# A change to a kernel

A Trainium2 kernel in Tile. Each change is traced through the code before it is run; then its result is given, and at the end why.

## The inputs

From the reference program:

~~~python
kernel_name = 'mk_perceiver_d2_seqx_r4_8e91da'
~~~

The reference program's inputs, by name, type and shape:

~~~text
x: float32 [32, 64, 256]
ctx_1024: float32 [32, 1601, 256]
mask_BxS2_ik0: int32 [32, 1601]
L0_xattn_wq: float32 [256, 256]
L0_xattn_bq: float32 [256]
L0_xattn_wk: float32 [256, 256]
L0_xattn_bk: float32 [256]
L0_xattn_wv: float32 [256, 256]
L0_xattn_bv: float32 [256]
L0_xattn_wo: float32 [256, 256]
L0_xattn_bo: float32 [256]
L0_attn_basis_q: float32 [32, 256]
L0_attn_phase_q: float32 [256, 32]
L0_attn_amp_q: float32 [256, 32]
L0_attn_basis_k: float32 [32, 256]
L0_attn_phase_k: float32 [256, 32]
L0_attn_amp_k: float32 [256, 32]
L0_attn_basis_v: float32 [32, 256]
L0_attn_phase_v: float32 [256, 32]
L0_attn_amp_v: float32 [256, 32]
L0_attn_basis_o: float32 [32, 256]
L0_attn_phase_o: float32 [256, 32]
L0_attn_amp_o: float32 [256, 32]
L0_ffn_Wg: float32 [256, 1]
L0_ffn_Wq: float32 [256, 256]
L0_ffn_Wk: float32 [256, 256]
L0_ffn_Wv: float32 [256, 256]
L0_ffn_Wo: float32 [256, 256]
L1_xattn_q_w: float32 [256, 256]
L1_xattn_q_b: float32 [256]
L1_xattn_k_w: float32 [256, 256]
L1_xattn_k_b: float32 [256]
L1_xattn_v_w: float32 [256, 256]
L1_xattn_v_b: float32 [256]
L1_attn_ln_gamma: float32 [256]
L1_attn_ln_beta: float32 [256]
L1_attn_w_qkv: float32 [256, 3072]
L1_attn_w_out: float32 [1024, 256]
L1_attn_log_temp: float32 [1]
L1_ffn_Wq: float32 [256, 512]
L1_ffn_bq: float32 [512]
L1_ffn_bn_gamma: float32 [64]
L1_ffn_bn_beta: float32 [64]
L1_ffn_sub_key0: float32 [32, 32]
L1_ffn_sub_key1: float32 [32, 32]
L1_ffn_expert_down: float32 [256, 256]
L1_ffn_expert_up: float32 [256, 256]
~~~

## The kernel

This version passes the check below. Parts that the changes do not touch are left out, as marked.

~~~python
import math
from contextlib import ExitStack
import concourse.bass as bass
import concourse.tile as tile
from concourse import bass_isa, mybir
from concourse._compat import with_exitstack
from concourse.masks import make_identity
F32 = mybir.dt.float32
F32R = mybir.dt.float32r
BF16 = mybir.dt.bfloat16
I32 = mybir.dt.int32
AF = mybir.ActivationFunctionType
ALU = mybir.AluOpType
AX = mybir.AxisListType
PSUM = bass.MemoryType.PSUM
DRAM = bass.MemoryType.DRAM
P = 128
NB, NQ, D = 32, 64, 256
NT = NB * NQ // P
NTOK = NB * NQ
NG = NB // 4
NK = 1601
NCH = (NK + P - 1) // P
NKP = NCH * P
NKE = NK + 1
KEYGROUPS = [(0, 3), (3, 3), (6, 3), (9, 2), (11, 2)]
KG = 3 * P
NATGROUPS = [(0, 401), (401, 400), (801, 400), (1201, 400)]
PARTS = (0, 0, 0, 1, 1, 2)
QPARTS = (0, 1, 2, 0, 1, 0)
NH = 32
INNER = 1024
MAGIC = 12582912.0
NEG = -1.0e30
def drain(steps):
    while True:
        try:
            next(steps)
        except StopIteration as end:
            return end.value
class Kernel:
    def __init__(self, ctx, tc, ins, out):
# ... lines 43 to 45 left out
        self.const = ctx.enter_context(tc.tile_pool(name="const", bufs=1))
        self.X = self.const.tile([P, NT, D], F32, tag="X", name="X")
        self.ident = self.const.tile([P, P], F32, tag="ident", name="ident")
        make_identity(nc, self.ident)
        self.identb = self.const.tile([P, P], BF16, tag="identb", name="identb")
        nc.vector.tensor_copy(self.identb, self.ident)
        self.mhalf = self.const.tile([P, 64], F32, tag="mhalf", name="mhalf")
        nc.gpsimd.memset(self.mhalf, -0.5)
        self.sc = ctx.enter_context(tc.tile_pool(name="sa1_sc", bufs=1))
        keep = ctx.enter_context(tc.tile_pool(name="keep", bufs=1, space=DRAM))
        self.hd = keep.tile([P, NT, D], F32, tag="hd", name="hd")
        self.wid = keep.tile([2, P, 3 * INNER], BF16, tag="wid", name="wid")
        self.wod = keep.tile([P, 8, D], BF16, tag="wod", name="wod")
        self.mh = self.const.tile([P, NT], F32, tag="mh", name="mh")
    def evac(self, dst, src):
        self.flip ^= 1
        if self.flip:
            self.nc.scalar.copy(dst, src)
        else:
            self.nc.vector.tensor_copy(dst, src)
    def load_natural(self, dst, src):
        self.nc.sync.dma_start(dst, src.rearrange("(n p) m -> p n m", p=P))
    def load_cols(self, pool, src, n, name):
        t = pool.tile([P, n], F32, tag=name, name=name)
        with self.nc.allow_non_contiguous_dma(reason="a bias, once"):
            self.nc.sync.dma_start(t, src.rearrange("(n p) -> p n", p=P))
        return t
    def load_row(self, pool, src, n, name):
        t = pool.tile([P, n], F32, tag=name, name=name)
        self.nc.sync.dma_start(t, src.unsqueeze(0).to_broadcast([P, n]))
        return t
    def load_weight(self, pool, name):
        w = pool.tile([P, 2, D], F32, tag=name, name=name)
        self.load_natural(w, self.ins[name])
        return w
    def load_weight_T(self, pool, ps, name):
        raw = pool.tile([P, 2, D], F32, tag="wraw", name=f"raw_{name}", bufs=2)
        self.load_natural(raw, self.ins[name])
        w = pool.tile([P, 2, D], F32, tag=name, name=name)
        for ic in range(2):
            tp = ps.tile([P, 512], F32, tag="mm", name=f"tp_{name}_{ic}")
            for oc in range(2):
                self.nc.tensor.transpose(
                    tp[:, oc * P : (oc + 1) * P], raw[:, oc, ic * P : (ic + 1) * P], self.ident
                )
            self.evac(w[:, ic, :], tp[:, :D])
        return w
    def inv_sqrt(self, pool, var, eps, name):
        nc = self.nc
        shape = list(var.shape)
        v = pool.tile(shape, F32, tag="isq_v", name=f"{name}_v")
        y = pool.tile(shape, F32, tag="isq_y", name=f"{name}_y")
        t = pool.tile(shape, F32, tag="isq_t", name=f"{name}_t")
# ... lines 99 to 106 left out
    def norm_stats(self, pool, src, name):
        nc = self.nc
        st = pool.tile([P, NT, 6], F32, tag="ln_st", name=f"{name}_st")
        mv = pool.tile([P, NT, 2], F32, tag="ln_mv", name=f"{name}_mv")
        for t in range(NT):
            nc.vector.bn_stats(st[:, t, :], src[:, t, :])
            nc.vector.bn_aggr(mv[:, t, :], st[:, t, :])
        return mv, self.inv_sqrt(pool, mv[:, :, 1], 1e-5, name)
    def layernorm_T(self, pool, ps, dst, name):
        nc = self.nc
        mv, rstd = self.norm_stats(pool, self.X, name)
        for g in range(4):
            xn = pool.tile([P, 4, D], F32, tag="ln_xn", name=f"{name}_xn{g}", bufs=2)
# ... lines 120 to 125 left out
            for cc in range(2):
                tp = ps.tile([P, 512], F32, tag="mm", name=f"{name}_tp{g}_{cc}")
# ... lines 128 to 132 left out
    def project(self, ps, w, xT, col, n, name):
        t = ps.tile([P, 512], F32, tag="mm", name=name)
        for cc in range(2):
            self.nc.tensor.matmul(
                t[:, :n], w[:, cc, col : col + P], xT[:, cc, :], start=(cc == 0), stop=(cc == 1)
            )
        return t
    def power(self, pool, v, name):
        nc = self.nc
        shape = list(v.shape)
        y = pool.tile(shape, F32, tag="rq_y", name=f"{name}_y")
        t = pool.tile(shape, F32, tag="rq_t", name=f"{name}_t")
        nc.gpsimd.tensor_tensor(y, v, self.mhalf[:, : shape[1]], ALU.pow)
        nc.gpsimd.tensor_tensor(t, y, y, ALU.mult)
        nc.gpsimd.tensor_tensor(t, t, v, ALU.mult)
        nc.gpsimd.tensor_scalar(t, t, -0.5, 1.5, ALU.mult, ALU.add)
        nc.gpsimd.tensor_tensor(y, y, t, ALU.mult)
        return y
    def rsqrt(self, pool, var, eps, name):
        v = pool.tile(list(var.shape), F32, tag="rq_v", name=f"{name}_v")
        self.nc.gpsimd.tensor_scalar(v, var, eps, None, ALU.add)
        return self.power(pool, v, name)
    def split_fp32r(self, pool, src, name, tag):
        nc = self.nc
        hi = pool.tile(list(src.shape), F32R, tag=f"{tag}_hi", name=f"{name}_hi")
        lo = pool.tile(list(src.shape), F32R, tag=f"{tag}_lo", name=f"{name}_lo")
        nc.vector.tensor_copy(hi, src)
        nc.vector.tensor_tensor(lo, src, hi.bitcast(F32), ALU.subtract)
        return hi, lo
    def cosine(self, pool, dst, ph, name, tags):
# ... lines 163 to 167 left out
        n = pool.tile(shape, F32, tag=tags[0], name=f"{name}_n")
        r = pool.tile(shape, F32, tag=tags[1], name=f"{name}_r")
# ... lines 170 to 177 left out
    WNAMES = (
# ... lines 179 to 181 left out
    def load_x(self, t, n):
        xin = self.ins["x"].rearrange("b q d -> (b q) d").rearrange("(t p) d -> p t d", p=P)
        self.nc.sync.dma_start(self.X[:, t : t + n, :], xin[:, t : t + n, :])
    def biases(self, wp, n, which):
        b = self.WNAMES[n][3]
        got = []
        for x in which:
            full = self.ins[b % x if n else b + x]
            if x == "v":
                got.append(self.load_row(wp, full, D, f"b{x}{n}"))
            else:
                got.append(self.load_cols(wp, full, 2, f"b{x}{n}"))
        return got
    def stream_setup(self, wp, bg, bank):
# ... lines 196 to 201 left out
        self.wT = wp.tile([P, D], F32, tag="wT", name="wT")
        self.woT = wp.tile([NH, D], F32, tag="woT", name="woT")
        self.basT = wp.tile([P, 2, P], F32, tag="basT", name="basT")
        ph = bg.tile([P, 2, 4 * NH], F32, tag="kz", name="ph")
        am = bg.tile([P, 2, 4 * NH], F32, tag="pT", name="am")
        bas = bg.tile([P, D], F32, tag="kT", name="bas")
# ... lines 208 to 215 left out
        self.own = wp.tile([P, 8], F32, tag="own", name="own")
# ... lines 217 to 219 left out
        self.blk = wp.tile([P, P], F32, tag="blk", name="blk")
# ... lines 221 to 223 left out
        self.blkb = wp.tile([P, P], BF16, tag="blkb", name="blkb")
        nc.vector.tensor_copy(self.blkb, self.blk)
        yield
        self.eye = wp.tile([P, NQ], F32, tag="eye", name="eye")
        nc.vector.tensor_tensor(self.eye, self.ident[:, :64], self.ident[:, 64:], ALU.add)
        tri = bg.tile([P, P], F32, tag="oT", name="tri")
# ... lines 230 to 234 left out
        self.tri = wp.tile([P, NQ], F32, tag="tri", name="tri64")
# ... lines 236 to 238 left out
        self.v2 = wp.tile([P, 4, 8, 32], F32, tag="v2", name="v2")
        nc.gpsimd.memset(self.v2, 0.0)
        nc.gpsimd.memset(self.v2[:, :, :, 16:17], 1.0)
        w = bg.tile([P, 2, 4 * NH], F32, tag="e", name="w_holo")
# ... lines 243 to 266 left out
        for c0 in (0, half):
            n = min(half, NK - c0)
            mi = bg.tile([NB, half], I32, tag="kz", name=f"mi{c0}")
# ... lines 270 to 272 left out
            mf = bg.tile([NB, half], BF16, tag="pT", name=f"mf{c0}")
# ... lines 274 to 276 left out
    def temperature(self):
        nc, sc = self.nc, self.sc
        lt = sc.tile([P, 1], F32, tag="lt", name="sa1_lt")
# ... lines 280 to 284 left out
        tr = sc.tile([P, 1], F32, tag="tr", name="sa1_tr")
        tg = sc.tile([P, 1], F32, tag="tg", name="sa1_tg")
# ... lines 287 to 295 left out
    def affine_grids(self, bg):
        nc = self.nc
        self.gb = []
        for i, x in enumerate(("gamma", "beta")):
# ... lines 300 to 305 left out
            m = self.sc.tile([P, 1], F32, tag="gb_m", name=f"sa1_{x}_m")
# ... lines 307 to 309 left out
            t = bg.tile([P, D], F32, tag="sp", name=f"sa1_{x}_t")
# ... lines 311 to 315 left out
    def weight_pieces(self, which):
        if which == "L1_attn_w_qkv":
            return [
                (self.ins[which][i * P : (i + 1) * P, c : c + 256], self.wid[i, :, c : c + 256])
                for i in range(2) for c in range(0, 3 * INNER, 256)
            ]
        return [
            (
                self.ins[which][i * P : (i + 1) * P, :], self.wod[:, i, :]
            )
            for i in range(8)
        ]
    def weight_max(self, bg, which, got):
        nc = self.nc
        for i, (src, _) in enumerate(self.weight_pieces(which)):
            shape = [P] + list(src.shape)[1:]
            w = bg.tile(shape, F32, tag="sp", name=f"{which}_a{i}")
# ... lines 333 to 340 left out
    def weight_grid(self, which, got):
        m = self.all_max(self.sc, got, f"{which}_am")
        yield
        yield
        self.wscale[which] = yield from self.grid_steps(self.sc, m, f"{which}_g")
        yield
    def weight_round(self, bg, which):
        nc = self.nc
        for i, (src, dst) in enumerate(self.weight_pieces(which)):
            shape = [P] + list(src.shape)[1:]
            w = bg.tile(shape, F32, tag="sp", name=f"{which}_b{i}")
# ... lines 352 to 354 left out
            r = bg.tile(shape, BF16, tag="spr", name=f"{which}_r{i}")
# ... lines 356 to 361 left out
    def twice_normed(self, small, bg, t):
        nc = self.nc
        h = bg.tile([P, D], F32, tag="sp", name=f"sa1_h{t}")
        for i, src in enumerate((self.X[:, t, :], h)):
            name = f"sa1_n{i}_{t}"
            st = small.tile([P, 2, 6], F32, tag="st", name=f"{name}_st")
            mv = small.tile([P, 2, 2], F32, tag="mv", name=f"{name}_mv")
# ... lines 369 to 383 left out
    def stream(self):
        nc, tc, ins = self.nc, self.tc, self.ins
        with ExitStack() as ctx:
            def pool(tag, bufs=1, **kw):
                return ctx.enter_context(tc.tile_pool(name=f"st_{tag}", bufs=bufs, **kw))
# ... lines 389 to 405 left out
            self.rows = dram.tile([NB, 3, NKP], BF16, tag="rows", name="rows")
            self.wscale = {}
            acc = ps_a.tile([P, 8, NQ], F32, tag="acc", name="acc")
            nc.vector.memset(acc, 0.0)
            def layer(b):
                return b // NB
            def nrows(b):
                return (96, 98) if layer(b) == 0 else (97, 99)
            banks = [0, 0]
            def bank(name):
                banks[0] += 1
                banks[1] ^= 1
                return ps_m.tile([P, 512], F32, tag=f"mm{banks[1]}", name=name)
            def normed(g, name):
                x = self.X[:, 2 * g : 2 * g + 2, :]
                st = small.tile([P, 2, 6], F32, tag="st", name=f"{name}_st{g}")
                mv = small.tile([P, 2, 2], F32, tag="mv", name=f"{name}_mv{g}")
# ... lines 423 to 428 left out
                xn = bg.tile([P, 2, D], F32, tag="xn", name=f"{name}_xn{g}")
# ... lines 430 to 442 left out
                xT = bg.tile([P, 2, 2 * P], F32, tag="xT", name=f"{name}_xT{g}")
# ... lines 444 to 446 left out
            def project(dst, w, xT, name):
                t = bank(name).rearrange("p (c n) -> p c n", c=2)
                for oc in range(2):
                    for cc in range(2):
                        nc.tensor.matmul(
                            t[:, oc, :], w[:, cc, oc * P : (oc + 1) * P], xT[:, cc, :],
                            start=(cc == 0), stop=(cc == 1),
                        )
                return t
            qsts = {}
            def queries(n, g):
# ... lines 458 to 462 left out
                qf = bg.tile([P, 2, 2 * P], F32, tag="qf", name=f"{name}_qf{g}")
# ... lines 464 to 469 left out
                qs = bg.tile([P, 3, 2, 2 * P], BF16, tag="e", name=f"{name}_qs{g}")
# ... lines 471 to 476 left out
                qd = dq.tile([3, D, 2 * P], BF16, tag="qd", name=f"{name}_qd{g}")
# ... lines 478 to 480 left out
                q = kq.tile([P, 16, 2 * P], BF16, tag="qst", name=f"{name}_qst{g}")
# ... lines 482 to 492 left out
            def heads_out(raw, name, f=""):
# ... lines 494 to 499 left out
                rs = small.tile([P, 16], F32, tag="rs", name=f"{name}_rc")
                nc.vector.reciprocal(rs, tp[:, :, 16])
                o = bg.tile([P, 16, 16], F32, tag=f + "o", name=f"{name}_o")
# ... lines 503 to 507 left out
            def flipped(o, name, f=""):
                tp = bank(f"{name}_oT").rearrange("p (c n) -> p c n", n=P)
                for c in range(2):
                    nc.tensor.transpose(tp[:, c, :], o[:, c * P : (c + 1) * P], self.ident)
                oT = bg.tile([P, 2, P], F32, tag=f + "oT", name=f"{name}_oTs")
                nc.scalar.copy(oT, tp[:, :2, :])
                yield
                return oT
            def finish(n, t):
                name = f"xa{n}_{t}"
                raw = bg.tile([P, 8, NQ], F32, tag="fraw", name=f"{name}_raw")
# ... lines 519 to 537 left out
            def attention(g, name, qT, kT, mask, out):
                def own_keys(t, c):
                    kz = bg.tile([P, 2, 8, NQ], F32, tag="kz", name=f"{name}_kz{g}_{t}_{c}")
                    for b in range(2):
                        nc.gpsimd.tensor_tensor(
                            kz[:, b],
                            kT[:, c, (2 * t + b) * NQ : (2 * t + b + 1) * NQ]
                            .unsqueeze(1).to_broadcast([P, 8, NQ]),
                            self.own.unsqueeze(2).to_broadcast([P, 8, NQ]), ALU.mult,
                        )
                        yield
                    return kz
                for t in range(2):
                    e = bg.tile([P, 2, 8, NQ], F32, tag="e", name=f"{name}_e{g}_{t}")
                    kz = yield from own_keys(t, 0)
                    for c in range(2):
                        sp = bank(f"{name}_s{g}_{t}_{c}").rearrange("p (h k) -> p h k", k=NQ)
                        if mask is not None:
                            nc.tensor.matmul(
                                sp, self.blkb,
                                mask[:, t, :].unsqueeze(1).to_broadcast([P, 8, NQ]),
                                start=True, stop=False,
                            )
# ... lines 561 to 567 left out
                        mx = small.tile([P, 8], F32, tag="mx8", name=f"{name}_mx{g}_{t}_{c}")
                        nc.vector.tensor_reduce(mx, sp, AX.X, ALU.max)
                        nc.vector.tensor_tensor(
                            e[:, c], sp, mx.unsqueeze(2).to_broadcast([P, 8, NQ]), ALU.subtract
                        )
                        yield
# ... lines 574 to 577 left out
                    pT = bg.tile([P, 8, P], F32, tag="pT", name=f"{name}_pT{g}_{t}")
# ... lines 579 to 599 left out
                    raw = bg.tile([P, 8, NQ], F32, tag="kz", name=f"{name}_raw{g}_{t}")
# ... lines 601 to 620 left out
            def self0(g):
# ... lines 622 to 628 left out
                rT = bg.tile([3 * NH, 2 * P], F32, tag="oT", name=f"sa0_rT{g}")
# ... lines 630 to 637 left out
                qT = bg.tile([P, 2, 2 * P], F32, tag="qf", name=f"sa0_qT{g}")
# ... lines 639 to 646 left out
                kT = bg.tile([P, 2, 2 * P], F32, tag="kT", name=f"sa0_kT{g}")
# ... lines 648 to 651 left out
                def out(t, oT):
# ... lines 653 to 658 left out
                    ro = bg.tile([NH, P], F32, tag="ro", name=f"sa0_rs{g}_{t}")
# ... lines 660 to 667 left out
            def ffn0(g):
# ... lines 669 to 676 left out
                def two(tag):
                    return small.tile([P, 2], F32, tag=f"ff_{tag}", name=f"ff0_{tag}{g}")
                def wide(tag, dt=F32):
                    return bg.tile([P, 2, NQ], dt, tag=f"ff_{tag}", name=f"ff0_{tag}{g}")
# ... lines 681 to 700 left out
                own, rank = two("own"), two("rank")
                eye2 = self.eye.unsqueeze(1).to_broadcast([P, 2, NQ])
                nc.vector.tensor_tensor(dg, row, eye2, ALU.mult)
                nc.vector.tensor_reduce(own, dg, AX.X, ALU.add)
                yield
                ob = own.unsqueeze(2).to_broadcast([P, 2, NQ])
                nc.vector.tensor_tensor(dg, row, ob, ALU.is_equal)
                nc.vector.tensor_tensor(
                    dg, dg, self.tri.unsqueeze(1).to_broadcast([P, 2, NQ]), ALU.mult
                )
                yield
# ... lines 712 to 726 left out
                qT = bg.tile([P, 2, 2 * P], F32, tag="qf", name=f"ff0_qT{g}")
# ... lines 728 to 730 left out
                kT = bg.tile([P, 2, 2 * P], F32, tag="kT", name=f"ff0_kT{g}")
# ... lines 732 to 736 left out
                def out(t, oT):
                    ao = bank(f"ff0_ao{g}_{t}")
                    for c in range(2):
                        nc.tensor.matmul(
                            ao[:, :D], oT[:, c, :], self.wff[3][:, c, :],
                            start=(c == 0), stop=(c == 1),
                        )
                    x = self.X[:, 2 * g + t, :]
                    nc.vector.scalar_tensor_tensor(
                        x, ao[:, :D], gsel[:, t : t + 1], x, ALU.mult, ALU.add
                    )
                    yield
                yield from attention(g, "ff0", qT, kT, mask, out)
            def load(b, g):
                c0, n = KEYGROUPS[g]
                raw = inp.tile([P, 2, KG], F32, tag="raw", name=f"raw{b}_{g}")
                nc.sync.dma_start(
                    raw[:, :, : n * P],
                    ins["ctx_1024"][b % NB, :, c0 * P : (c0 + n) * P].rearrange(
                        "(c p) n -> p c n", p=P
                    ),
                )
                return raw
            def split(b, g, raw):
                n = KEYGROUPS[g][1] * P
                hi = inp.tile([P, 2, KG], F32R, tag="chi", name=f"chi{b}_{g}")
                lo = inp.tile([P, 2, KG], F32R, tag="clo", name=f"clo{b}_{g}")
                nc.vector.tensor_copy(hi[:, :, :n], raw[:, :, :n])
                nc.gpsimd.tensor_tensor(
                    lo[:, :, :n], raw[:, :, :n], hi[:, :, :n].bitcast(F32), ALU.subtract
                )
                return hi, lo
            kds, vs, ksts = {}, {}, {}
            seq = [(b, g) for b in range(2 * NB) for g in range(len(KEYGROUPS))]
            def weight(n, x):
                raw = inp.tile([P, 2, D], F32, tag="raw", name=f"wraw{n}_{x}")
                self.load_natural(raw, ins[self.WNAMES[n][x]])
                return raw
            def cut(raw, n, x):
                return self.split_fp32r(wp, raw, f"w{n}_{x}", f"w{x}")
            def projections():
# ... lines 778 to 782 left out
                for i, (b, g) in enumerate(seq):
                    c0, n = KEYGROUPS[g]
                    k0 = c0 * P
                    m = min(n * P, NKE - k0)
                    if b % NB == 0 and g == 0:
                        parts[i + 1] = split(*seq[i + 1], raws.pop(i + 1))
                        if b == 0:
# ... lines 790 to 793 left out
                    if g == 0:
                        kds[b] = dkv.tile([3, D, NKP], BF16, tag="kd", name=f"kd{b}")
                        vs[b] = []
                    v = vp_.tile(
# ... lines 798 to 801 left out
                    if i + 2 < len(seq):
                        raws[i + 2] = load(*seq[i + 2])
                    if i + 1 < len(seq) and i + 1 in raws:
                        parts[i + 1] = split(*seq[i + 1], raws.pop(i + 1))
                    hi, lo = parts.pop(i)
                    ks = work.tile([P, 3, 2, KG], BF16, tag="ks", name=f"ks{b}_{g}")
                    r = work.tile([P, 2, KG], F32, tag="kr", name=f"kr{b}_{g}", bufs=1)
# ... lines 809 to 854 left out
            PER_BATCH = sum(
                12 * max(min(n * P, NKE - c0 * P), P) + 6 * D * n for c0, n in KEYGROUPS
            )
            def fetch(u):
                b, q4 = divmod(u, 4)
                first, NA = (1, 98) if layer(b) == 0 else (0, 99)
                k = kp_.tile([P, 4, NKE], BF16, tag="kst", name=f"kst{u}")
# ... lines 862 to 868 left out
                nc.sync.dma_start(
                    k[96:NA, :, :NK],
                    self.rows[b % NB, first:, :NK].unsqueeze(1).to_broadcast([NA - 96, 4, NK]),
                )
                ksts[u] = k
            def tokens(u):
                b, q4 = divmod(u, 4)
                return qsts[b // 4], 4 * q4, slice((b % 4) * NQ, (b % 4 + 1) * NQ)
            def maxima(u):
                q, h0, tok = tokens(u)
                k = ksts[u]
                NR, NA = nrows(u // 4)
                mx = small.tile([P, 2, 4], F32, tag="mx", name=f"mx{u}")
                mm = small.tile([P, 2, 3], BF16, tag="mm", name=f"mm{u}")
                nc.gpsimd.memset(mm[:, :, 0:1], 1.0)
                for p in range(2):
                    for g, (k0, n) in enumerate(NATGROUPS):
                        sp = ps_n.tile([P, 512], F32, tag="sp", name=f"sp{u}_{p}_{g}")
# ... lines 887 to 893 left out
                neg = small.tile([P, 2], F32, tag="neg", name=f"neg{u}")
# ... lines 895 to 898 left out
                rp = ps_t.tile([P, 512], F32, tag="tp", name=f"rp{u}")
# ... lines 900 to 909 left out
            def probabilities(u, i):
                q, h0, tok = tokens(u)
                k = ksts[u]
                NA = nrows(u // 4)[1]
                two = min(2, NCH - 2 * i)
                m = min(P, NK - 2 * i * P)
                sp = ps_t.tile([P, 2, 4, NQ], F32, tag="tp", name=f"tp{u}_{i}")
# ... lines 917 to 923 left out
                e = pt.tile([P, 2, 4, NQ], F32, tag="e", name=f"e{u}_{i}")
                nc.scalar.activation(e[:m, :two], sp[:m, :two], AF.Exp)
                return e
            def weighted(u, i, e):
                b, q4 = divmod(u, 4)
                slot = 2 * q4 + b % 2
                v = vs[b]
                for c in range(2 * i, min(2 * i + 2, NCH)):
                    m = min(P, NK - c * P)
                    for h in range(4):
                        nc.tensor.matmul(
                            acc[32 * h : 32 * h + 17, slot, :], v[c][:m, 4 * q4 + h, :],
                            e[:m, c - 2 * i, h, :], start=(c == 0), stop=(c == NCH - 1),
                        )
            NU = 2 * NB * 4
            proj = projections()
            made = [0]
            def keys_values(target, slack=0.0):
                while made[0] < target * PER_BATCH and (
                    banks[0] < 2 or made[0] < (target - slack) * PER_BATCH
                ):
                    got = next(proj, None)
                    if got is None:
                        return
                    made[0] += got
            ends, spare, groups, current = [], [], [], []
            def prepare():
                yield from self.affine_grids(bg)
                for which, n in (("L1_attn_w_qkv", 24), ("L1_attn_w_out", 8)):
                    got = self.sc.tile([P, n], F32, tag=f"wm{n}", name=f"{which}_m")
                    yield from self.weight_max(bg, which, got)
                    yield from self.weight_grid(which, got)
                    yield from self.weight_round(bg, which)
                yield from self.temperature()
            def end_step():
                for queue in (ends, spare):
                    while queue:
# ... lines 961 to 964 left out
                        if n == 1:
                            spare.append((2, t, self.twice_normed(small, bg, t)))
                        elif n == 0 and t % 2 == 1:
                            g = t // 2
                            groups.append((128 + 16 * g - 2, self0(g)))
                            groups.append((128 + 16 * g - 1, ffn0(g)))
            def group_step():
                while current or groups:
                    if not current:
                        groups.sort(key=lambda x: x[0])
                        current.append(groups.pop(0)[1])
                    if next(current[0], True) is None:
                        return
                    current.pop()
# ... lines 979 to 981 left out
            self.wq = wp.tile([P, 2, D], F32, tag="wq", name="wq")
            self.load_natural(self.wq, ins[self.WNAMES[0][0]])
            self.bq, self.bk, self.bv = self.biases(wp, 0, "q"), self.biases(wp, 0, "k"), []
            ones = bg.tile([NB, NKP], BF16, tag="e", name="ones")
# ... lines 986 to 998 left out
            LEAD = 1.5
# ... lines 1000 to 1005 left out
            for u in range(NU):
                b, q4 = divmod(u, 4)
                if u == 132:
                    spare.append((2, 0, prepare()))
                if u % 16 == 1 and u + 15 < NU:
                    groups.append((u + 15, queries(*divmod((u + 15) // 16, NG))))
                if u + 2 < NU and u + 2 not in ksts:
                    keys_values((u + 2) // 4 + 1)
                    fetch(u + 2)
                nat = maxima(u + 1) if u + 1 < NU else iter(())
                for i in range(4):
# ... lines 1017 to 1021 left out
                    for done in late:
                        weighted(*done)
                        if done[1] == 6 and done[0] % 8 == 7:
                            n, t = divmod(done[0] // 8, NT)
                            ends.append((n, t, finish(n, t)))
# ... lines 1027 to 1038 left out
            while ends or spare:
                end_step()
            assert not groups and not current
    def all_max(self, pool, cols, name):
        nc = self.nc
        part = pool.tile([P, 1], F32, tag="am_part", name=f"{name}_part")
        got = pool.tile([P, 1], F32, tag=name, name=name)
        nc.vector.tensor_reduce(part, cols, AX.X, ALU.max)
        nc.gpsimd.partition_all_reduce(got, part, P, bass_isa.ReduceOp.max)
        return got
    def grid_steps(self, pool, m, name):
        nc = self.nc
        m2 = pool.tile([P, 1], F32, tag="gr_m", name=f"{name}_m")
        f = pool.tile([P, 1], F32, tag="gr_f", name=f"{name}_f")
        c = pool.tile([P, 1], F32, tag="gr_c", name=f"{name}_c")
        s = pool.tile([P, 1], F32, tag=f"{name}_s", name=f"{name}_s")
        inv = pool.tile([P, 1], F32, tag=f"{name}_i", name=f"{name}_i")
# ... lines 1056 to 1066 left out
    def grid(self, pool, m, name):
        return drain(self.grid_steps(pool, m, name))
    def times(self, pool, a, b, name):
        t = pool.tile([P, 1], F32, tag=name, name=name)
        self.nc.vector.tensor_tensor(t, a, b, ALU.mult)
        return t
    def below(self, pool, k, name):
        c = pool.tile([P, 1], F32, tag=name, name=name)
        self.nc.vector.tensor_scalar(c, k, 1.0, 0.5, ALU.min, ALU.mult)
        self.nc.vector.tensor_scalar(c, c, -0.5, None, ALU.add)
        return c
    def exact_exp(self, pool, x, name):
        nc = self.nc
        n = pool.tile([P, 1], F32, tag="ex_n", name=f"{name}_n")
        r = pool.tile([P, 1], F32, tag="ex_r", name=f"{name}_r")
        p = pool.tile([P, 1], F32, tag="ex_p", name=f"{name}_p")
        e = pool.tile([P, 1], I32, tag="ex_e", name=f"{name}_e")
# ... lines 1084 to 1098 left out
    def l1_self(self, one, qk):
        nc, tc, sc = self.nc, self.tc, self.sc
        temp = self.temp
        with ExitStack() as ctx:
            keep = ctx.enter_context(tc.tile_pool(name="sa1_keep", bufs=1))
            small = ctx.enter_context(tc.tile_pool(name="sa1_small", bufs=2))
            psum = ctx.enter_context(tc.tile_pool(name="sa1_ps", bufs=1, space=PSUM))
            wout = keep.tile([P, 8, D], BF16, tag="wout", name="sa1_wout")
            v2 = keep.tile([P, NB, 512], BF16, tag="v2", name="sa1_v2")
            rz = keep.tile([P, NT, 2, 8], F32, tag="rz", name="sa1_rz")
            negb = keep.tile([P, P], BF16, tag="negb", name="sa1_negb")
            hw = ctx.enter_context(ExitStack())
            hwp = hw.enter_context(tc.tile_pool(name="sa1_hw", bufs=1, side="right"))
            hT = hwp.tile([P, 2, NTOK], BF16, tag="hT", name="sa1_hT")
            wi = hwp.tile([P, 2, 3 * INNER], BF16, tag="wi", name="sa1_wi")
            first = hw.enter_context(ExitStack())
            h_pool = first.enter_context(tc.tile_pool(name="sa1_h", bufs=1))
            ctx.enter_context(tc.manual_schedule())
            turns = {}
            def two(name, tags=(0, 1, 2, 3)):
                turns[tags] = turns.get(tags, -1) + 1
                tag = tags[turns[tags] % len(tags)]
                return psum.tile([P, 1024], F32, tag=f"ps{tag}", name=name)
            def whole(name, shape, dt=F32):
                return fl.tile(shape, dt, tag=name.split("@")[0], name=f"sa1_{name}")
            h = h_pool.tile([P, NT, D], F32, tag="h", name="sa1_h")
# ... lines 1125 to 1131 left out
            fl = first.enter_context(tc.tile_pool(name="sa1_hf", bufs=2))
            s_h, i_h = self.grid(sc, self.all_max(sc, self.mh, "sa1_mhm"), "sa1_gh")
            s_w, s_o = self.wscale["L1_attn_w_qkv"][0], self.wscale["L1_attn_w_out"][0]
            for g in range(4):
# ... lines 1136 to 1142 left out
                for cc in range(2):
                    for i in range(4):
# ... lines 1145 to 1150 left out
                        )
                dst = hT[:, :, g * 512 : (g + 1) * 512].rearrange("p c (i n) -> p c i n", n=P)
                nc.scalar.copy(dst[:, 0], tp[:, 0])
                nc.vector.tensor_copy(dst[:, 1], tp[:, 1])
            first.close()
            fl = hw.enter_context(tc.tile_pool(name="sa1_fl", bufs=3, side="right"))
            def qkv(n, name):
                t = two(f"{name}{n}").rearrange("p (i n) -> p i n", i=2)
                if n < 32:
                    oc, g = divmod(n, 2)
                    for cc in range(2):
                        for i in range(2):
                            k = (2 * g + i) * 512
                            nc.tensor.matmul(
                                t[:, i, :], wi[:, cc, oc * P : (oc + 1) * P],
                                hT[:, cc, k : k + 512], start=(cc == 0), stop=(cc == 1),
                            )
                    return (
# ... lines 1169 to 1172 left out
                for i in range(2):
                    k = (2 * b2 + i) * NQ
                    for cc in range(2):
                        for x in range(2):
                            nc.tensor.matmul(
                                t[64 * x : 64 * x + 64, i, :], hT[:, cc, k : k + NQ],
                                wi[:, cc, 2 * INNER :].rearrange(
                                    "p (m x n) -> p m x n", m=4, x=2
# ... lines 1181 to 1184 left out
            mx = sc.tile([P, 48], F32, tag="mxq", name="sa1_mxq")
# ... lines 1186 to 1200 left out
            def scaled(n, x, k, c, share):
                t = whole(f"fi@s{n}", list(x.shape))
                if n % share == share - 1:
                    nc.vector.tensor_scalar(t, x, k, c, ALU.mult, ALU.add)
                else:
                    nc.scalar.activation(t, x, AF.Identity, bias=c, scale=k)
                return t
            def floored(t, dst):
                nc.vector.tensor_scalar(dst, t, MAGIC, MAGIC, ALU.add, ALU.subtract)
# ... lines 1210 to 1218 left out
            fl = ctx.enter_context(tc.tile_pool(name="sa1_fl2", bufs=3))
            def e(t):
                return qk[:, t].rearrange("p s a n -> p (s a n)").bitcast(F32)
            def dots(t, name, tags=(0, 1, 2, 3)):
                d = two(name, tags).rearrange("p (j a k) -> p j a k", j=2, k=NQ)
                for p in range(8):
                    for b2 in range(2):
                        n = slice(b2 * NQ, (b2 + 1) * NQ)
                        for j in range(2):
                            r = slice(64 * j, 64 * j + 64)
                            nc.tensor.matmul(
                                d[n, j, p, :], qk[r, t, 0, p, n], qk[r, t, 1, p, n],
                                start=True, stop=True,
                            )
                return d.rearrange("p j a k -> p (j a) k")
            mx = sc.tile([P, NT], F32, tag="mxd", name="sa1_mxd")
# ... lines 1235 to 1246 left out
            for t in range(NT + 2):
                if t + 1 < NT:
                    held[t + 1] = dots(t + 1, f"sa1_dq{t + 1}", (0, 1))
                if t < NT:
# ... lines 1251 to 1254 left out
                    top = small.tile([P, 16], F32, tag="top", name=f"sa1_top{t}")
                    tr = small.tile([P, 16], F32, tag="tr", name=f"sa1_topr{t}")
                    tb = small.tile([P, 16], F32, tag="tb", name=f"sa1_topb{t}")
                    tn = small.tile([P, 16], BF16, tag="tn", name=f"sa1_topn{t}")
# ... lines 1259 to 1270 left out
                if 1 <= t <= NT:
                    r, b, tn = held[t - 1]
                    u = two(f"sa1_u{t - 1}", (2, 3)).rearrange("p (j a k) -> p j a k", j=2, k=NQ)
                    for j in range(2):
# ... lines 1275 to 1277 left out
                        nc.tensor.matmul(
                            u[:, j], self.identb,
                            tn[:, a].unsqueeze(2).to_broadcast([P, 8, NQ]),
                            start=False, stop=True,
                        )
# ... lines 1283 to 1297 left out
            mx = sc.tile([P, NT], F32, tag="mxo", name="sa1_mxo")
            for t in range(NT + 2):
                if t < NT:
# ... lines 1301 to 1307 left out
                    nc.gpsimd.tensor_tensor(
                        x_, et, rows[:, t].unsqueeze(2).to_broadcast([P, 16, NQ]), ALU.mult
                    )
                    nc.vector.tensor_scalar(rf, xf, MAGIC, MAGIC, ALU.add, ALU.subtract)
# ... lines 1312 to 1357 left out
            mf = sc.tile([P, NT // 4], F32, tag="mxf", name="sa1_mxf")
# ... lines 1359 to 1395 left out
            def add(t, n):
                r = whole(f"r@f{t}", [P, 4, D], BF16)[:, :n, :]
                b = whole(f"b@f{t}", [P, 4, D], BF16)[:, :n, :]
                y = ys[t // 4][:, t % 4 : t % 4 + n, :]
                nc.vector.tensor_scalar(r, y, MAGIC, MAGIC, ALU.add, ALU.subtract)
                nc.vector.tensor_tensor(b, y, r, ALU.is_lt)
                nc.vector.tensor_tensor(r, r, b, ALU.subtract)
                x = self.X[:, t : t + n, :]
                nc.vector.scalar_tensor_tensor(x, r, s_f, x, ALU.mult, ALU.add)
            return self.pk_front(ctx, qk, add, two)
    NE, NKEY, PAD = 256, 32, 36
    SENT, HIT = -1.0e30, 1.0e30
    def pk_setup(self, one, psum):
        nc, ins, NKEY = self.nc, self.ins, self.NKEY
        def tile(name, shape):
            return one.tile(shape, F32, tag=name, name=f"pk_{name}")
# ... lines 1412 to 1426 left out
        for i in range(2):
            h = slice(64 * i, 64 * i + 64)
            nc.sync.dma_start(self.gam[h], ins["L1_ffn_bn_gamma"].unsqueeze(1))
            nc.sync.dma_start(self.bet[h], ins["L1_ffn_bn_beta"].unsqueeze(1))
        self.load_natural(self.up, ins["L1_ffn_expert_up"])
        yield
# ... lines 1433 to 1466 left out
        yield
    def pk_products(self, gp, hT, g, ecs):
        for i, ec in enumerate(ecs):
            for cc in range(2):
                self.nc.tensor.matmul(
                    gp[:, i, :], self.dT[:, cc, ec * P : (ec + 1) * P],
                    hT[:, cc, g * 512 : (g + 1) * 512], start=(cc == 0), stop=(cc == 1),
                )
    def pk_front(self, ctx, qk, add, two):
        nc, tc = self.nc, self.tc
        small = ctx.enter_context(tc.tile_pool(name="pk_fs", bufs=2))
        work = ctx.enter_context(tc.tile_pool(name="pk_fw", bufs=2))
        flat = qk.rearrange("p t s a n -> p (t s a n)").bitcast(F32)
        hT = flat[:, : 2 * NTOK].rearrange("p (c n) -> p c n", c=2)
        qT = flat[:, 2 * NTOK : 6 * NTOK].rearrange("p (c n) -> p c n", c=4)
        G = flat[:, 6 * NTOK :].rearrange("p (c n) -> p c n", c=2)
        st = small.tile([P, 4, 4, 6], F32, tag="st", name="pk_st")
        def banks(name):
            return two(name).rearrange("p (i n) -> p i n", i=2)
        def normed(t, n):
            st = small.tile([P, 4, 6], F32, tag="lst", name=f"pk_lst{t}")
            mv = small.tile([P, 4, 2], F32, tag="lmv", name=f"pk_lmv{t}")
# ... lines 1489 to 1492 left out
            xn = work.tile([P, 4, D], F32, tag="xn", name=f"pk_xn{t}")
# ... lines 1494 to 1500 left out
            off = small.tile([P, 4], F32, tag="off", name=f"pk_off{t}")
# ... lines 1502 to 1509 left out
        def flipped(t, n, xn):
            tp = banks(f"pk_xt{t}")
            for cc in range(2):
                for i in range(n):
                    nc.tensor.transpose(
                        tp[:, cc, i * P : (i + 1) * P], xn[:, i, cc * P : (cc + 1) * P],
                        self.ident,
                    )
            nc.scalar.copy(hT[:, :, t * P : (t + n) * P], tp[:, :, : n * P])
        def queries(t, n, c2):
            sl = slice(t * P, (t + n) * P)
            q = banks(f"pk_q{t}_{c2}")
            for i in range(2):
                c = 2 * c2 + i
                for cc in range(2):
                    nc.tensor.matmul(
                        q[:, i, : n * P], self.wqx[:, cc, c * P : (c + 1) * P], hT[:, cc, sl],
                        start=(cc == 0), stop=(cc == 1),
                    )
# ... lines 1529 to 1533 left out
        def query_stats(g):
            for c in range(4):
                nc.vector.bn_stats(st[:, c, g, :], qT[:, c, g * 512 : (g + 1) * 512])
# ... lines 1537 to 1562 left out
        mv = small.tile([P, 8, 2], F32, tag="mv", name="pk_mv")
        for c in range(4):
            nc.vector.bn_aggr(mv[:, c, :], st[:, c].rearrange("p a b -> p (a b)"))
        def one(name):
            return small.tile([P, 1], F32, tag=name, name=f"pk_{name}")
# ... lines 1568 to 1571 left out
        gp = banks("pk_gp0")
        self.pk_products(gp, hT, 0, (0, 1))
        nc.scalar.activation(G[:, :, :512], gp, AF.Gelu)
        nc.vector.tensor_copy(mv[:, 4:, :].rearrange("p c i -> p (c i)"), mp[:, :8])
        less, var, y, t = one("less"), one("var"), one("bn_y"), one("bn_t")
        dm = small.tile([P, 8], F32, tag="dm", name="pk_dm")
# ... lines 1578 to 1590 left out
        )
        return hT, qT, G
    def l1_ffn(self, hT, qT, G):
        nc, tc = self.nc, self.tc
        NE, NKEY, PAD, SENT, HIT = self.NE, self.NKEY, self.PAD, self.SENT, self.HIT
        with ExitStack() as ctx:
            big = ctx.enter_context(tc.tile_pool(name="pk_big", bufs=1))
            small = ctx.enter_context(tc.tile_pool(name="pk_small", bufs=2))
            work = ctx.enter_context(tc.tile_pool(name="pk_w", bufs=2))
            psum = ctx.enter_context(tc.tile_pool(name="pk_ps", bufs=2, space=PSUM))
            ctx.enter_context(tc.manual_schedule())
            n2 = big.tile([P, NT, 16], F32, tag="n2", name="pk_n2")
            ss = [big.tile([P, 16, PAD], F32, tag=f"s{i}", name=f"pk_s{i}") for i in range(3)]
            for s in ss:
                nc.gpsimd.memset(s[:, :, NKEY:], SENT)
            def bank(name, tag):
                return psum.tile([P, 512], F32, tag=tag, name=name, bufs=1 + (tag in "bce"))
            def squared(g, c):
                q = qT[:, c, g * 512 : (g + 1) * 512]
                q2 = work.tile([P, 512], F32, tag="q2", name=f"pk_q2{g}_{c}", bufs=4)
                nc.scalar.activation(q2, q, AF.Square, bias=self.shift, scale=self.scl)
                if g == 0:
                    nc.vector.tensor_scalar(q, q, self.scl, self.shift, ALU.mult, ALU.add)
                else:
                    nc.scalar.activation(q, q, AF.Identity, bias=self.shift, scale=self.scl)
                return q2
            def length(g, c, i, q2):
                nc.tensor.matmul(
                    nps[g][:, i, c, :], q2[:, i * P : (i + 1) * P], self.grp,
                    start=True, stop=True,
                )
            def lengths(g, c):
                if c == 0:
                    nps[g] = bank(f"pk_np{g}", "a")[:, :64].rearrange(
                        "p (i c g) -> p i c g", i=4, c=4
                    )
                q2 = squared(g, c)
                for i in range(4):
                    length(g, c, i, q2)
            def rooted(g, i, n):
                v = n2[:, 4 * g + i : 4 * g + i + n, :]
                np_ = nps[g][:, i : i + n].rearrange("p i c g -> p i (c g)")
                nc.scalar.activation(v, np_, AF.Sqrt)
            def inverted(g, i, n):
                v = n2[:, 4 * g + i : 4 * g + i + n, :]
                nc.vector.tensor_scalar(v, v, 1e-12, None, ALU.max)
                nc.vector.reciprocal(v, v)
            def scores(t):
                sp = bank(f"pk_sp{t}", "b")
                for c in range(4):
                    nc.tensor.matmul(
                        sp[:, c * P : (c + 1) * P], qT[:, c, t * P : (t + 1) * P], self.kbd,
                        start=True, stop=True,
                    )
                raw = work.tile([P, 16, NKEY], F32, tag="sraw", name=f"pk_sraw{t}")
                nc.scalar.copy(raw.rearrange("p g k -> p (g k)"), sp)
                raws[t] = raw
            def scaled(t):
                nc.gpsimd.tensor_tensor(
                    ss[t % 3][:, :, :NKEY], raws.pop(t),
                    n2[:, t, :].unsqueeze(2).to_broadcast([P, 16, NKEY]), ALU.mult,
                )
            def raised(t):
                w = work.tile([P, 16, NKEY], F32, tag="w", name=f"pk_wt{t}", bufs=3)
                nc.scalar.activation(w, ss[t % 3][:, :, :NKEY], AF.Exp)
                return w
            def chosen(t, w):
                s = ss[t % 3]
                m8 = work.tile([P, 16, 8], F32, tag="m8", name=f"pk_m8{t}")
                for g in range(16):
                    nc.vector.max(m8[:, g, :], s[:, g, :NKEY])
                nc.vector.memset(m8[:, :, 4:], SENT)
                hit = work.tile([P, 16, PAD], F32, tag="hit", name=f"pk_hit{t}")
                for g in range(16):
                    nc.vector.match_replace(hit[:, g, :], m8[:, g, :], s[:, g, :], HIT)
                later(t)
                nc.vector.scalar_tensor_tensor(
                    w, hit[:, :, :NKEY], HIT, w, ALU.is_equal, ALU.mult
                )
                z = work.tile([P, 8, 2], F32, tag="z", name=f"pk_z{t}")
                nc.vector.tensor_reduce(z.rearrange("p h s -> p (h s)"), w, AX.X, ALU.add)
                nc.vector.reciprocal(z, z)
                w4 = w.rearrange("p (h s) k -> p h s k", s=2)
                past = work.tile([P, 8], F32, tag="past", name=f"pk_past{t}")
                nc.vector.tensor_reduce(past, w4[:, :, 0, 8:], AX.X, ALU.add)
                w0 = work.tile([P, 8, 8], F32, tag="w0", name=f"pk_w0{t}")
                zz = work.tile([P, 8], F32, tag="zz", name=f"pk_zz{t}")
                nc.vector.tensor_tensor(zz, z[:, :, 0], z[:, :, 1], ALU.mult)
                nc.vector.tensor_tensor(past, past, z[:, :, 0], ALU.mult)
                nc.vector.tensor_tensor(
                    w0, w4[:, :, 0, :8], zz.unsqueeze(2).to_broadcast([P, 8, 8]), ALU.mult
                )
                rest = work.tile([P, 1], F32, tag="rest", name=f"pk_rest{t}")
                nc.vector.tensor_reduce(rest, past, AX.X, ALU.add)
                pr = work.tile([P, 8, 8, NKEY], F32, tag="pr", name=f"pk_pr{t}")
                for h in range(8):
                    eng = nc.vector if t == NT - 1 and h % 2 else nc.gpsimd
                    eng.tensor_tensor(
                        pr[:, h], w0[:, h, :].unsqueeze(2).to_broadcast([P, 8, NKEY]),
                        w4[:, h, 1, :].unsqueeze(1).to_broadcast([P, 8, NKEY]), ALU.mult,
                    )
                last = pr[:, 0, 7, NKEY - 1 :]
                nc.gpsimd.tensor_tensor(last, last, rest, ALU.add)
                return pr
            outv = self.out.rearrange("b q d -> (b q) d").rearrange("(t p) d -> t p d", p=P)
            def summed(t):
                wps[t] = bank(f"pk_we{t}", "c")
                prf = prs.pop(t).rearrange("p h i k -> p h (i k)")
                for ec in range(2):
                    for h in range(8):
                        nc.tensor.matmul(
                            wps[t][:, ec * P : (ec + 1) * P], prf[:, h, ec * P : (ec + 1) * P],
                            self.ident, start=(h == 0), stop=(h == 7),
                        )
            def weighted(t):
                aT = work.tile([P, 2, P], F32, tag="aT", name=f"pk_aT{t}")
                nc.vector.tensor_tensor(
                    aT, wps.pop(t)[:, :D].rearrange("p (c n) -> p c n", c=2),
                    G[:, :, t * P : (t + 1) * P], ALU.mult,
                )
                aTs[t] = aT
            def applied(t):
                aT = aTs.pop(t)
                ops[t] = bank(f"pk_op{t}", "d")
                for ec in range(2):
                    nc.tensor.matmul(
                        ops[t][:, :D], aT[:, ec, :], self.up[:, ec, :],
                        start=(ec == 0), stop=(ec == 1),
                    )
            def finished(t):
                y = work.tile([P, D], F32, tag="y", name=f"pk_y{t}")
                nc.vector.tensor_tensor(y, ops.pop(t)[:, :D], self.X[:, t, :], ALU.add)
                nc.sync.dma_start(outv[t], y)
            def later(t):
                if t == 0:
                    inverted(0, 1, 1)
                    scaled(1)
                    raise_(1)
                if t == 1:
                    inverted(0, 2, 2)
                    scaled(2)
                    raise_(2)
                if t % 4 == 2 and t < NT - 2:
                    inverted(t // 4 + 1, 0, 4)
                if 0 < t < NT - 2:
                    scaled(t + 2)
                if 0 <= t - 3:
                    finished(t - 3)
                if 0 <= t - 2 < NT:
                    weighted(t - 2)
            raws, nps, ws, prs, wps, aTs, ops = {}, {}, {}, {}, {}, {}, {}
            def raise_(t):
                ws[t] = raised(t)
            nps[0] = bank("pk_np0", "a")[:, :64].rearrange("p (i c g) -> p i c g", i=4, c=4)
            q2s = [squared(0, c) for c in range(4)]
            for c in range(4):
                length(0, c, 0, q2s[c])
            rooted(0, 0, 1)
            inverted(0, 0, 1)
            scores(0)
# ... lines 1751 to 1753 left out
            for i in range(1, 4):
                for c in range(4):
                    length(0, c, i, q2s[c])
                if i == 1:
                    rooted(0, 1, 1)
            rooted(0, 2, 2)
            for c in range(3):
                lengths(1, c)
            gps = {}
            for t in range(-1, NT + 3):
                if 2 < t + 1 < NT:
                    raise_(t + 1)
                g, c = divmod(t + 6, 4)
                if 0 <= g < 4 and t > 0:
                    lengths(g, c)
                if 0 < t < NT - 2:
                    scores(t + 2)
                for i in {-1: (2,), 0: (3,), 3: (4,), 4: (5,), 6: (6,), 7: (7,)}.get(t, ()):
                    gps[i] = bank(f"pk_gp{i}", "e")
                    self.pk_products(gps[i].unsqueeze(1), hT, i // 2, (i % 2,))
                if t in (2, 4, 8):
                    for i in sorted(gps):
                        sl = slice(i // 2 * 512, i // 2 * 512 + 512)
                        nc.scalar.activation(G[:, i % 2, sl], gps.pop(i), AF.Gelu)
                if g < 4 and c == 3:
                    rooted(g, 0, 4)
                if 0 <= t < NT:
                    prs[t] = chosen(t, ws.pop(t))
# ... lines 1782 to 1785 left out
                if 1 <= t <= NT:
# ... lines 1787 to 1789 left out
    def run(self):
        self.stream()
        with self.tc.tile_pool(name="pk_one", bufs=1) as one, self.tc.manual_schedule():
            held = one.tile([P, NT, 2, 8, P], BF16, tag="qk", name="sa1_qk")
            self.l1_ffn(*self.l1_self(one, held))
@with_exitstack
def kernel_body(ctx: ExitStack, tc: tile.TileContext, ins: dict, out: bass.AP):
    Kernel(ctx, tc, ins, out).run()
def kernel(**inputs):
# ... lines 1799 to 1803 left out
    for name, value in inputs.items():
# ... lines 1805 to 1811 left out
        ins[name] = nc.dram_tensor(
            f"in_{name}_dram", a.shape, mybir.dt.from_np(a.dtype), kind="ExternalInput"
        ).ap()
    out = nc.dram_tensor("out_0_dram", (NB, NQ, D), F32, kind="ExternalOutput").ap()
# ... lines 1816 to 1820 left out
~~~

## The check

Each version is built for the chip and then run in the instruction-level simulator with its race detector on. The run must end, and the outputs must be finite and agree with the reference within bounds. A version can fail by a data race, a semaphore race, a deadlock, NaN or inf, wrong values, a read of memory that it has not written, or a refusal by the build. The simulator fills memory that was never written with NaN and refuses most reads of bytes that still belong to an earlier tile. Tile gives a tile its slot at its first write; tiles of one tag take their slots in the order in which the code first writes them, while other ready work may be reordered; a deadlock over slots is found when the kernel is built.

## Change 1, to the kernel above

~~~diff
--- before.py
+++ after.py
@@ -1757,10 +1757,8 @@
                 if i == 1:
                     rooted(0, 1, 1)
             rooted(0, 2, 2)
-            for c in range(3):
-                lengths(1, c)
             gps = {}
-            for t in range(-1, NT + 3):
+            for t in range(NT + 3):
                 if 2 < t + 1 < NT:
                     raise_(t + 1)
                 g, c = divmod(t + 6, 4)
@@ -1768,14 +1766,11 @@
                     lengths(g, c)
                 if 0 < t < NT - 2:
                     scores(t + 2)
-                for i in {-1: (2,), 0: (3,), 3: (4,), 4: (5,), 6: (6,), 7: (7,)}.get(t, ()):
-                    gps[i] = bank(f"pk_gp{i}", "e")
-                    self.pk_products(gps[i].unsqueeze(1), hT, i // 2, (i % 2,))
-                if t in (2, 4, 8):
+                if t in (2, 5, 8):
                     for i in sorted(gps):
                         sl = slice(i // 2 * 512, i // 2 * 512 + 512)
                         nc.scalar.activation(G[:, i % 2, sl], gps.pop(i), AF.Gelu)
-                if g < 4 and c == 3:
+                if g < 4 and c == 3 and t > 1:
                     rooted(g, 0, 4)
                 if 0 <= t < NT:
                     prs[t] = chosen(t, ws.pop(t))
@@ -1783,6 +1778,13 @@
                     later(t)
                 if t == 0:
                     scores(2)
+                    for c in range(3):
+                        lengths(1, c)
+                if t == 1:
+                    rooted(1, 0, 4)
+                for i in {0: (2,), 1: (3,), 3: (4,), 4: (5,), 6: (6,), 7: (7,)}.get(t, ()):
+                    gps[i] = bank(f"pk_gp{i}", "e")
+                    self.pk_products(gps[i].unsqueeze(1), hT, i // 2, (i % 2,))
                 if 1 <= t <= NT:
                     summed(t - 1)
                 if 2 <= t <= NT + 1:
~~~

### Trace

1. The diff, hunk by hunk.
 - Hunk 1a removes `for c in range(3): lengths(1, c)` before the loop. It touches PSUM tag "a" (`nps[1]`), work tag "q2" and `qT[:, 0..2, 512:1024]`.
 - Hunk 1b starts the loop at t = 0, not -1.
 - Hunk 2a removes the expert-product block (tag "e", `gps`) from before the Gelu, and the Gelu trips go from (2, 4, 8) to (2, 5, 8).
 - Hunk 2b adds `t > 1` to the guard of `rooted(g, 0, 4)`.
 - Hunk 3 adds `lengths(1, 0..2)` at t = 0 after `scores(2)`, `rooted(1, 0, 4)` at t = 1, and the product block with map {0:2, 1:3, 3:4, 4:5, 6:6, 7:7}, all before `summed`.

2. Dropped trip t = -1. NT = 16, since 32*64/128 = 16. In the old code t = -1 gave divmod(5, 4) = (1, 1). `raise_` needs 2 < t+1, `lengths` needs t > 0, `scores` needs 0 < t, `chosen` needs 0 <= t, and `summed` needs 1 <= t. Only product 2 was issued. The line between `chosen` and `later(t)` is left out, so `later(-1)` may have run. In its body -1 % 4 is 3, and the finished and weighted guards need t >= 3 and t >= 2. It would have done nothing, so the trip carried only product 2, which moves to t = 0.

3. Are all four chunks of group 1 still produced, once each? At t = 0, divmod(6, 4) = (1, 2), and the call at the loop top is blocked by `t > 0`. The added lines then issue c = 0, 1, 2. `lengths(1, 0)` creates `nps[1]`. At t = 1, divmod(7, 4) = (1, 3) issues `lengths(1, 3)`, which finds `nps[1]`. At t = 2, (2, 0) creates `nps[2]`. The sequence is complete and nothing is doubled. A doubled call would apply the in-place scale to q twice, and that does not occur.

4. Is q of group 1 rewritten before its readers? `squared(1, c)` writes `qT[:, c, 512:1024]` through `nc.scalar.activation(q, q, AF.Identity, ...)`. `scores(t)` reads `qT[:, c, t * P : (t + 1) * P]`. `scores(2)` at t = 0 reads columns 256:384 and `scores(3)` at t = 1 reads 384:512, both in group 0, finished before the loop. The first reader of group 1 is `scores(4)` at t = 2, after `lengths(1, 3)` at t = 1. The reads follow the writes in program order, so the tracked dependency has the right direction.

5. PSUM tag "a" has `bufs=1 + (tag in "bce")` = 1. `nps[0]` is last read by `rooted(0, 2, 2)`, before the loop. `nps[1]` is first written at t = 0. Its last write is `lengths(1, 3)` near the top of t = 1. Its read, `rooted(1, 0, 4)`, comes after `chosen(1)`. `nps[2]` is first written at t = 2, after that read. Had the old position been kept too, the read would run twice, but `t > 1` excludes it. The other roots remain: t = 5 gives (2, 3) and t = 9 gives (3, 3); t = 13 has g = 4 and is excluded. Each length matmul is a single start/stop group on its own columns. The Trainium skill page on PSUM says that a first matmul clears written bits and not data, so neighbours already written in the bank keep their values.

6. Is the root of group 1 taken before it is inverted? `later(2)` is called inside `chosen(2)`, and t % 4 == 2 gives `inverted(1, 0, 4)` on `n2[:, 4:8]`. `rooted(1, 0, 4)` writes those rows at the end of t = 1. The first consumer is `scaled(4)`, in the same `later(2)` after the inversion. At t = 1, `later(1)` inverts rows 2 and 3 only, and `scaled(2)`, `scaled(3)` read rows 2 and 3. None touches rows 4 to 7. For group 2, the root at t = 5 precedes the inversion at t = 6. This closes.

7. Tag "q2" has bufs=4. Group 0 uses four tiles, last read by `length(0, c, 3, q2s[c])` before the loop. The tiles of `lengths(1, 0..2)` at t = 0 take slots 0 to 2, and `lengths(1, 3)` takes slot 3. `lengths(2, 0)` at t = 2 takes the slot of (1, 0), whose four matmuls are issued at t = 0. No slot is requested ahead of its last reader.

8. Tag "e" has 2 buffers. Products: gp2 at the end of t = 0, gp3 at the end of t = 1. Gelu at t = 2 pops 2 and 3. gp4 at the end of t = 3 reuses gp2's slot after that read, and gp5 at t = 4 reuses gp3's. With the old trip 4 only gp4 would exist at the Gelu, because the products now come later in the trip; the change to 5 matches this. Gelu at t = 5 pops 4 and 5. gp6 at t = 6 and gp7 at t = 7 follow; Gelu at t = 8 pops both. At most two are live. Total banks stay 1+2+2+1+2 = 8.

9. Does any reader of G now come before its Gelu? `weighted(t - 2)` runs in `later(t)`. Products 2 and 3 fill columns 512:1024, tiles 4 to 7, first read at t = 6, written at t = 2. Products 4 and 5 fill tiles 8 to 11, first read at t = 10, written at t = 5. Products 6 and 7 fill tiles 12 to 15, first read at t = 14, written at t = 8. Columns 0:512 come from the printed `nc.scalar.activation(G[:, :, :512], gp, AF.Gelu)`. hT, qT and G are 4096, 8192 and 4096 fp32 columns of the 16384 in `flat`, disjoint, so the later products still read an intact hT.

10. Can the in-order queues close a cycle, given `tc.manual_schedule()`?
 - TensorE at t = 0 and 1: `scores(2)`, lengths(1, 0..2), gp2, lengths(1, 3), `scores(3)`, gp3, `summed(0)`.
 - ScalarE: `raise_(1)`, raw copy 2, squares of group 1, squares (1, 3), raw copy 3, `raise_(2)`, `rooted(1)`.
 - Lengths wait on ScalarE squares issued earlier in the program. `raise_(2)` waits on GpSimd `scaled(2)`, behind the pr products of t = 0 and VectorE `inverted(0, 2, 2)`.
 - `lengths(2, 0)` on TensorE waits for `rooted(1)`. Does anything before `rooted(1)` need a later TensorE instruction? VectorE's `chosen(1)` reads scores and w; its `later(1)` has no `weighted` or `finished`. `weighted(0)` is in `later(2)` and needs `summed(0)`, already ahead of `lengths(2, 0)`.
 - gp4 waits for the Gelu of t = 2, issued one trip earlier. Every wait points backwards in program order.

11. The other rotating tags. "sraw" has two buffers: raw 2 at t = 0 comes after `scaled(1)` popped raw 1, and raw 3 at t = 1 finds the slot of raw 1 free; this order is unchanged. The tags "w", "hit", "pr", "c" and "d" keep their sequence.

12. Legality. `rooted` is a ScalarE read of PSUM into SBUF, and the products write one bank: `gps[i].unsqueeze(1)` is [P, 1, 512] fp32, 2 KiB. No new operand shape or engine appears. The function tables change order among Sqrt, Gelu and Exp. By the Trainium skill page on ScalarE, a compiler pass places the needed table load before each activation. Python names: `gps = {}` is still defined before the loop, and each pop has its key.

13. Weighing. No step leaves a fault. The riskiest new access is the delayed `rooted(1, 0, 4)` read of the single "a" bank, between the last length of group 1 and `nps[2]`. It is closed by `if t == 1: rooted(1, 0, 4)` preceding t = 2's `lengths(2, 0)` and `inverted(1, 0, 4)`. The Gelu move is closed by the first reads of each G block at t = 6, 10 and 14. The forecast is that the version passes.

Verdict before the run: it passes the check (chance of passing: 95 in 100).

### Result

The version passed the check.

## Why change 1 passed

A near version deadlocked:

~~~text
DeadlockException: Deadlock detected!
Tile pk_gp7_72662 (needed by I-72663, InstMatmult from kernel.py::1471) is waiting for a slot of tag 'e' of pool 'pk_ps' (bufs=2); all of that tag's slots are held by pk_gp5_72352, pk_gp6_72559.
If the tiles on a line above must be live at the same time, raise bufs= for their tag or give some of them another tag.
  line 1818, in kernel: with tile.TileContext(nc) as tc:
~~~

From that version to this one:

~~~diff
--- before.py
+++ after.py
@@ -1767,5 +1767,5 @@
                 if 0 < t < NT - 2:
                     scores(t + 2)
-                if t in (2, 4, 8):
+                if t in (2, 5, 8):
                     for i in sorted(gps):
                         sl = slice(i // 2 * 512, i // 2 * 512 + 512)
~~~

The tightest place is PSUM tag "e" of `pk_ps`, which `bufs=1 + (tag in "bce")` gives two slots. The products now come after the Gelu block in a trip, so a Gelu drains only products of earlier trips. gp2 and gp3 are made in trips 0 and 1 and popped at 2. gp4 and gp5 are made in trips 3 and 4 and popped at 5. gp6 and gp7 are made in trips 6 and 7 and popped at 8. `if t in (2, 5, 8):` therefore leaves no more than two tiles live.

The near version has `if t in (2, 4, 8):`. At trip 4 only gp4 exists and is popped. gp5 is made later in that trip and gp6 in trip 6. gp7 in trip 7 then finds both slots held, and the next Gelu, in trip 8, is issued only after gp7's matmul. The message says exactly this: `pk_gp7_72662` waits, with the slots held by `pk_gp5_72352` and `pk_gp6_72559`. The rule comes from the code's slot count and the message. In the kernel before the change, the products stood above the Gelu block, so gp5, issued in trip 4, was drained in that same trip.

The later Gelu still precedes its reader: `weighted(t - 2)` first needs tile 8 at trip 10.

On a chip. No chip run of this version is shown, and a pass in the simulator leaves that open.

The trace in hindsight. The forecast was right. Step 8 decided it: it counted two live "e" tiles and noted that "With the old trip 4 only gp4 would exist at the Gelu", which is the state the near version's deadlock grows from, though it did not carry that case on to gp7. Step 2 met a left-out line beside `later(t)` and marked `later(-1)` as a possibility; step 11's raw 1 rests on left-out lines before the loop. The pass settles, for the simulator, the doubts about the single "a" bank, the four "q2" slots and the in-order queues of step 10.

To carry over. When producers of a rotating PSUM tag move from before to after their consumer within a loop trip, list per trip which tiles are live against `bufs`, and confirm that each drain trip falls after both tiles of its pair are made and before the next pair needs a slot.
